# A change to a kernel

A Trainium2 kernel in raw Bass. Each change is traced through the code before it is run; then its result is given, and at the end why.

## The inputs

The reference program's inputs, by name, type and shape:

~~~text
x: float32 [4, 512, 512]
ctx_2048: float32 [4, 64, 512]
mask_BxSxS2_ff0: float32 [4, 512, 64]
g_xattn: float32 [2]
g_ffn: float32 [2]
L0_xattn_wq: float32 [512, 2048]
L0_xattn_wk: float32 [512, 512]
L0_xattn_wv: float32 [512, 512]
L0_xattn_wo: float32 [2048, 512]
L0_xattn_wk_ctx: float32 [512, 512]
L0_xattn_wv_ctx: float32 [512, 512]
L0_xattn_q_norm_w: float32 [128]
L0_xattn_k_norm_w: float32 [128]
L0_ffn_gate_w: float32 [16, 512]
L0_ffn_w_gate: float32 [16, 512, 352]
L0_ffn_w_up: float32 [16, 512, 352]
L0_ffn_w_down: float32 [16, 352, 512]
L0_ffn_sw_gate: float32 [512, 704]
L0_ffn_sw_up: float32 [512, 704]
L0_ffn_sw_down: float32 [704, 512]
L1_xattn_wq: float32 [512, 512]
L1_xattn_bq: float32 [512]
L1_xattn_wk: float32 [512, 512]
L1_xattn_bk: float32 [512]
L1_xattn_wv: float32 [512, 512]
L1_xattn_bv: float32 [512]
L1_xattn_wo: float32 [512, 512]
L1_xattn_bo: float32 [512]
L1_ffn_w1: float32 [2048, 512]
L1_ffn_g1: float32 [512]
L1_ffn_w2: float32 [2048, 512]
L1_ffn_g2: float32 [512]
L1_ffn_w3: float32 [512, 2048]
L1_ffn_g3: float32 [2048]
~~~

## The kernel

This version passes the check below. Parts that the changes do not touch are left out, as marked.

~~~python
from contextlib import ExitStack
import numpy as np
import concourse.bass as bass
from concourse import mybir
F32 = mybir.dt.float32
F32R = mybir.dt.float32r
BF16 = mybir.dt.bfloat16
F16 = mybir.dt.float16
I32 = mybir.dt.int32
ALU = mybir.AluOpType
ACT = mybir.ActivationFunctionType
AX = mybir.AxisListType
P = 128
B = 4
L = 512
D = 512
KD = D // P
NT = B * L // P
BT = L // P
T = 64
HD = 128
KVH = 4
GH = 4
KEYS = T + L
E = 16
TOPK = 4
I = 352
IS = 704
# ... lines 29 to 40 left out
class Chain:
    def __init__(self, eng, sem):
        self.eng, self.sem, self.before, self.count = eng, sem, 0, 0
    def base(self, before):
        self.before, self.count = before, 0
# ... lines 46 to 48 left out
    def order(self):
        self.eng.wait_ge(self.sem, self.before + self.count)
class Scope:
# ... lines 52 to 57 left out
    def sb(self, name, shape, dt=F32):
        return self.ctx.enter_context(self.nc.sbuf_tensor(f"{self.stage}_{name}", shape, dt))
    def ps(self, name, shape, dt=F32):
        return self.ctx.enter_context(self.nc.psum_tensor(f"{self.stage}_{name}", shape, dt))
    def sem(self, name):
        self.sems.append(self.nc.alloc_semaphore(f"{self.stage}_{name}"))
        return self.sems[-1]
def hold(eng):
    eng.nop(nofuse=True)
def mm3(pe, out, lhs_hi, lhs_lo, rhs_hi, rhs_lo, first, last):
    pe.matmul(out, lhs_hi, rhs_lo, start=first, stop=False)
    pe.matmul(out, lhs_lo, rhs_hi, start=False, stop=False)
    return pe.matmul(out, lhs_hi, rhs_hi, start=False, stop=last)
def attention0_stage(nc, x, ident, tri, gates, xT, xh, xl, next_weights, next_loaded, xn_dram, x_in, ctx_in, wq_in, wk_in, wv_in, wo_in, wkc_in, wvc_in, qw_in, kw_in, g_xattn, g_ffn,
                     consts, kctx_dram, vctx_dram, ffn_in, tern_dram, total_dram, mean):
    PE_ORDER = {"last": "W0 W1 W2 W3 R0 P0 P1 V0 R1 P2 V1 P3 V2 R2 P4 V3 R3 V4", -3: "Z0 Z1 R0 R1 R2 R3 C0 C1",
                -2: "k0 k1 q0 q1 H0 q2 q3 H1",
                -1: "k0 k1 G0 K T R q0 q1 q2 q3",
                "first": "S0 S1 k0 k1 G1 S2 R q0 S3 q1 K T q2 q3",
                0: "S0 W0 W1 S1 W2 W3 P0 k0 k1 S2 R P1 V0 q0 P2 V1 S3 P3 K V2 q1 T P4 V3 q2 V4 q3",
                1: "S0 W0 W1 S1 W2 W3 P0 k0 k1 S2 R P1 V0 S3 K q0 T V1 q1 q2 q3",
# ... lines 79 to 94 stand in the diff
    BEGIN, END = -3, SLOTS + 2
# ... lines 96 to 101 stand in the diff
    AHEAD = {"S": 0, "W": -2, "k": 2, "P": -1, "V": -1, "K": 1, "T": 1, "q": 2, "R": 5}
    def steps(order, s):
        kind = s if s < 0 else "first" if s == 0 else "last" if s == SLOTS else s % BT
# ... lines 105 to 113 left out
    def bank_order(firsts):
        taken = []
        for s in range(BEGIN, END):
            for name, i in steps(PE_ORDER, s):
# ... lines 118 to 124 left out
                elif live(s, AHEAD[name]):
                    taken.append((name, s + AHEAD[name], i))
        return {use: (n % 2, taken[n - 2] if n > 1 else None) for n, use in enumerate(taken)}
    A_USE = bank_order("WkVqCG")
    TR_USE = bank_order("PKTZRH")
# ... lines 130 to 146 left out
    def tile(t):
        return t + 1
    def opened(t):
        return t + 2
    def batch(t):
        return t // BT + 1
    def head(h):
        return lambda t: GH * t + h + 1
    def turn(kt):
        return lambda t: 14 * (t // BT) + (0, 2, 5, 9)[t % BT] + kt + 1
# ... lines 157 to 160 left out
    def until(eng, sem, count, t, m):
        if m is not None:
            assert count(t) > 0
            eng.wait_ge(sem, count(t) + (count(t + PERIOD) - count(t)) * m)
        elif count(t) > 0:
            eng.wait_ge(sem, count(t))
    def keys(t):
        return T + P * (t % BT + 1)
    def par(t):
        return t // BT % 2
    with ExitStack() as ctx:
        s_ = Scope(nc, ctx, "a0")
# ... lines 173 to 175 left out
        wkvh = s_.sb("wkvh", [P, KD, 2 * HD], F32R)
        wkvl = s_.sb("wkvl", [P, KD, 2 * HD], F32R)
        cw = {n: s_.sb(f"cos_{n}", [P, BT, HD]) for n in "qk"}
        sw = {n: s_.sb(f"sin_{n}", [P, BT, 2, HD // 2]) for n in "qk"}
        kw = s_.sb("kw", [P, HD])
        causal = s_.sb("causal", [P, P], BF16)
# ... lines 182 to 199 stand in the diff
        ssc, msc, src = (s_.sb(n, [P, 2, KVH]) for n in ("ssc", "msc", "src"))
        nmax, rs, rec = (s_.sb(n, [P, 2, GH]) for n in ("nmax", "rs", "rec"))
        pw = s_.sb("pw", [P, 2, 512])
# ... lines 203 to 207 left out
        wrow = sq[:].rearrange("p h d -> p (h d)")[:, 0:2 * HD].rearrange("p (j d) -> p j d", j=2)
        ctx_raw = qa[:].rearrange("p u h d -> p (u h d)")[:, 0:2 * D].rearrange("p (t d) -> p t d", t=2)
        wkv = pw[:].rearrange("p u n -> p (u n)").rearrange("p (k a n) -> p k a n", k=KD, a=2)
        even, odd = (pr[u][:].rearrange("p h n -> p (h n)") for u in range(2))
# ... lines 212 to 224 stand in the diff
        TR = s_.ps("TR", [P, 2, 512])
        A = s_.ps("A", [P, 2, 512])
        ctx_loaded, tab_loaded, raw_loaded = s_.sem("ctx_loaded"), s_.sem("tab_loaded"), s_.sem("raw_loaded")
# ... lines 228 to 231 left out
        late_ready = s_.sem("late_ready")
        ident_loaded, causal_loaded, gates_loaded, tri_loaded = (s_.sem(n) for n in ("ident_loaded", "causal_loaded", "gates_loaded", "tri_loaded"))
        x_loaded = [s_.sem(f"x_loaded{b}") for b in range(B)]
        x_stats, x_var, x_rstd, xn_ready, xn_turned, xT_ready, gates_ready = (s_.sem(n) for n in (
            "x_stats", "x_var", "x_rstd", "xn_ready", "xn_turned", "xT_ready", "gates_ready"))
        whi_ready, wlo_ready, xhi_ready, xlo_ready = (s_.sem(n) for n in ("whi_ready", "wlo_ready", "xhi_ready", "xlo_ready"))
        s_full, o_full, wo_full, q_full, kv_full, ck_full, cv_full = (s_.sem(n) for n in (
            "s_full", "o_full", "wo_full", "q_full", "kv_full", "ck_full", "cv_full"))
# ... lines 240 to 245 stand in the diff
        ck_sq, ck_sum, ck_done, ck_ms, ck_rs, ck_ready, ck_copied, cv_copied = (s_.sem(n) for n in (
            "ck_sq", "ck_sum", "ck_done", "ck_ms", "ck_rs", "ck_ready", "ck_copied", "cv_copied"))
        ck_stored, cv_stored, ck_loaded, cv_loaded = (s_.sem(n) for n in ("ck_stored", "cv_stored", "ck_loaded", "cv_loaded"))
# ... lines 249 to 256 left out
        SPLIT = KEYS // 2
# ... lines 258 to 260 left out
        def tok(t):
            return slice(t % PERIOD * P, (t % PERIOD + 1) * P)
        def key_cols(t):
# ... lines 264 to 269 stand in the diff
                def load_pair(g, dst, first_in, second_in, sem):
                    for a, src in enumerate((first_in, second_in)):
                        sp.dma_start(dst[:, :, a], src[:, bass.ds(g * HD, HD)].rearrange("(k p) n -> p k n", p=P)).then_inc(sem, 16)
                def load_q(g):
                    sp.dma_start(raw[:], wq_in[:, bass.ds(g * GH * HD, GH * HD)].rearrange("(k p) n -> p k n", p=P)).then_inc(raw_loaded, 16)
                def load_o(g):
                    sp.dma_start(raw[:], wo_in[bass.ds(g * GH * HD, GH * HD), :].rearrange("(k p) n -> p k n", p=P)).then_inc(raw_loaded, 16)
# ... lines 277 to 282 left out
                def store_tern(n):
                    sp.dma_start(tern_piece(n // FFN_PIECES, n % FFN_PIECES), tern[:, n % 2]).then_inc(tern_stored[n % 2], 16)
                def load_x(b):
# ... lines 286 to 295 stand in the diff
                def store_values(c):
                    sp.wait_ge(cv_copied, c + 1)
                    sp.dma_start(vctx_dram[c * P:(c + 1) * P], vc[:, c]).then_inc(cv_stored, 16)
# ... lines 299 to 308 left out
                sp.dma_start(causal_in, consts["causal"]).then_inc(causal_loaded, 16)
                for k in range(KD):
                    sp.dma_start(wvc[k], wvc_in[k * P:(k + 1) * P]).then_inc(wvc_loaded, 16)
                sp.dma_start(graw[:, :, 0], g_xattn.partition_broadcast(P), allow_slow_non_contiguous=True).then_inc(gates_loaded, 16)
                sp.dma_start(graw[:, :, 1], g_ffn.partition_broadcast(P), allow_slow_non_contiguous=True).then_inc(gates_loaded, 16)
                for b in range(1, B):
# ... lines 315 to 322 left out
                load_piece(0)
                load_piece(1)
# ... lines 325 to 330 stand in the diff
                sp.wait_ge(cv_stored, 32)
                for s in range(SLOTS):
# ... lines 333 to 340 stand in the diff
                        if s % PERIOD == 3:
                            sp.wait_ge(wlo_ready, 8 * g)
# ... lines 343 to 363 left out
                    if s == NEXT_WEIGHTS_SLOT:
                        sp.wait_ge(xlo_ready, s + 4)
                        for j, (src, pieces) in enumerate(zip(next_weights, ([(0, IS)], [(IS // P * P, IS), (0, IS // P * P)]))):
                            for k in range(KD):
                                at = L + j * IS
                                for lo, hi in pieces:
                                    sp.dma_start(xT[:, k, at:at + hi - lo], src[k * P:(k + 1) * P, lo:hi]).then_inc(next_loaded[j][k], 16)
# ... lines 371 to 388 left out
            def _(act):
                act.wait_ge(ident_loaded, 16)
                act.activation(ident_b[:], ident[:], ACT.Copy).then_inc(half_ready, 1)
                def do(name, i, s, m):
                    if name == "z":
                        act.wait_ge(ctx_turned, i + 1)
                        act.activation(ctxT[i], TR[:, TR_USE["Z", i, 0][0]].rearrange("p (k t) -> p k t", k=KD),
                                       ACT.Copy).then_inc(ctx_copied, 1)
                    if name == "r" and s < SLOTS and row(s, 5, i) is not None:
                        t = row(s, 5, i)
                        act.wait_ge(xn_turned, t + 1)
                        act.activation(xT[:, :, tok(t)], TR[:, TR_USE["R", t, 0][0]].rearrange("p (k t) -> p k t", k=KD),
                                       ACT.Copy).then_inc(xT_ready, 1)
                    if name == "u" and (s == BEGIN or s % PERIOD == PERIOD - 3):
                        t = 0 if s == BEGIN else s + 3
                        if live(t, 0):
                            act.wait_ge(wkv_loaded, 32 * (t // PERIOD + 1))
                            until(act, kv_full, tile, t - 1, m)
                            act.activation(wkvh[:], wkv.rearrange("p k a n -> p k (a n)"), ACT.Copy).then_inc(kvh_ready, 1)
                    if name == "c":
# ... lines 409 to 411 left out
                        act.activation(csq, A[:, A_USE["C", i, 0][0]].rearrange("p (h d) -> p h d", h=KVH), ACT.Square).then_inc(ck_sq, 1)
                    if name == "h":
                        act.wait_ge(ck_turned, i + 1)
                        act.activation(kcT[:, i], TR[:, TR_USE["H", i, 0][0]].rearrange("p (h n) -> p h n", h=KVH), ACT.Copy).then_inc(ck_copied, 1)
                    if name == "d":
                        act.wait_ge(cv_full, i + 1)
                        act.activation(vc[:, i], A[:, A_USE["G", i, 0][0]], ACT.Copy).then_inc(cv_copied, 1)
# ... lines 419 to 425 stand in the diff
                    if name == "L" and s == SLOTS:
                        act.wait_ge(xT_ready, PERIOD + BT)
                        for k in (0, 2):
                            act.activation(xh[:, k:k + 2], xT[:, k:k + 2, 0:L], ACT.Copy).then_inc(xh_ready, 1)
                    if name == "w" and (s == BEGIN or s % PERIOD in (1, PERIOD - 2)):
                        part = 1 if s % PERIOD == 1 else 0
                        t = 0 if s == BEGIN else s + (2, -1)[part]
                        if live(t, 0):
                            until(act, raw_loaded, loads(part), t, m)
                            until(act, (q_full, wo_full)[part], (tile, opened)[part], t - 1, m)
                            for k in range(KD):
                                act.activation(whi[:, part, k], raw[:, k], ACT.Copy).then_inc(whi_ready, 1)
# ... lines 438 to 441 left out
                    if name == "x" and live(s, 3):
# ... lines 443 to 446 left out
                        act.activation(xch[:, t % 2], xT[:, :, tok(t)], ACT.Copy).then_inc(xhi_ready, 1)
                    if name == "e" and live(s, 0):
# ... lines 449 to 454 left out
                    if name == "n" and live(s, 0):
                        h = ACT_HEAD
                        until(act, s_rec, head(h), s, m)
                        act.activation(pr[s % 2][:, h, 0:keys(s)], pr[s % 2][:, h, 0:keys(s)], ACT.Copy,
                                       scale=rec[:, s % 2, h:h + 1]).then_inc(p_act, 1)
                    if name == "g" and live(s, -1):
                        t = s - 1
# ... lines 462 to 471 stand in the diff
                        act.activation(oth[:], A[:, A_USE["V", t, 0][0]], ACT.Copy).then_inc(o_hi, 1)
                    if name == "k" and live(s, 1):
                        t = s + 1
                        until(act, k_turned, tile, t, m)
                        act.activation(kT_hi[:, par(t), key_cols(t)], TR[:, TR_USE["K", t, 0][0], 0:P], ACT.Copy).then_inc(kT_ready, 1)
                    if name == "t" and live(s, 1):
                        t = s + 1
                        until(act, q_turned, tile, t, m)
                        act.activation(qT_hi, TR[:, TR_USE["T", t, 0][0]], ACT.Copy).then_inc(qT_ready, 1)
                    if name == "v" and live(s, 2):
                        t = s + 2
                        bank = A[:, A_USE["k", t, 0][0]]
# ... lines 484 to 491 stand in the diff
                        if t == 0:
                            act.wait_ge(tab_ready, TABLES)
                        act.activation(sq[:, 0:GH], A[:, A_USE["q", t, 0][0]].rearrange("p (h d) -> p h d", h=GH),
                                       ACT.Square).then_inc(q_sq, 1)
                walk(act, ACT_ORDER, do)
            @block.vector
# ... lines 498 to 509 stand in the diff
                        if t >= PERIOD:
                            ve.wait_ge(wo_done, SLOTS - PERIOD + t - PERIOD + 1)
# ... lines 512 to 518 left out
                    if name == "X" and row(s, 5, i) is not None:
# ... lines 520 to 526 left out
                        ve.tensor_scalar(xn[:, u], x[:, t % PERIOD], mv[:, u, 0:1], rstd[:, u:u + 1], ALU.subtract, ALU.mult).then_inc(xn_ready, 1)
                    if name == "r":
# ... lines 529 to 531 left out
                        ve.tensor_copy(xT[:, :, tok(t)], S[:, i].rearrange("p (k t) -> p k t", k=KD)).then_inc(xT_ready, 1)
                    if name == "L" and s == SLOTS + 1:
                        for n, k in enumerate((0, 2)):
                            ve.wait_ge(xh_ready, n + 1)
                            ve.tensor_tensor(xl[:, k:k + 2], xT[:, k:k + 2, 0:L], xh[:, k:k + 2].bitcast(F32), ALU.subtract).then_inc(xl_ready, 1)
                    if name == "b":
                        ve.wait_ge(kw_loaded, 16)
                        ve.tensor_scalar(kw[:], wrow[:, 1], float(np.sqrt(np.float32(HD))), None, ALU.mult).then_inc(tab_ready, 1)
                        ve.wait_ge(tab_ready, 3)
                    if name == "u":
                        ve.wait_ge(kvh_ready, 1)
                        ve.tensor_tensor(wkvl[:], wkv.rearrange("p k a n -> p k (a n)"), wkvh[:].bitcast(F32), ALU.subtract).then_inc(kvl_ready, 1)
                    if name == "w":
# ... lines 545 to 547 left out
                        ve.tensor_tensor(cw[q][:], cw["q"][:], wr.unsqueeze(1).broadcast_to([P, BT, HD]), ALU.mult).then_inc(tab_ready, 1)
                        swapped = wr.rearrange("p (s d) -> p s d", s=2)[:, ::-1, :].unsqueeze(1).broadcast_to([P, BT, 2, HD // 2])
                        ve.tensor_tensor(sw[q][:], sw["q"][:], swapped, ALU.mult).then_inc(tab_ready, 1)
                        if i == 1:
                            ve.wait_ge(causal_loaded, 16)
                            ve.tensor_copy(causal[:], causal_in).then_inc(tab_ready, 1)
                            ve.wait_ge(tab_ready, TABLES)
                    if name == "c":
                        ve.wait_ge(ck_sq, i + 1)
                        ve.tensor_reduce(ssc[:, i], csq, AX.X, ALU.add).then_inc(ck_sum, 1)
                        ve.tensor_tensor(kc[:, i], A[:, A_USE["C", i, 0][0]].rearrange("p (h d) -> p h d", h=KVH),
                                         kw[:].unsqueeze(1).broadcast_to([P, KVH, HD]), ALU.mult).then_inc(ck_done, 1)
                    if name == "M" and live(s, 0):
                        until(ve, s_full, head(i), s, m)
                        ve.tensor_reduce(nmax[:, s % 2, i:i + 1], pair(s, i), AX.X, ALU.max, negate=True).then_inc(s_max, 1)
                    if name == "j" and s == TOTAL_SLOT and i == 0:
                        ve.wait_ge(piece_used, PIECES)
                        ve.tensor_reduce(thr[:], sabs[:].rearrange("p (j o) -> p j o", j=3), AX.X, ALU.add).then_inc(total_ready, 1)
                    if name == "j" and s == TOTAL_SLOT + 1 and i == 0:
                        ve.wait_ge(total_loaded, 16)
                        ve.tensor_reduce(mean[:], pw[:, 0, 0:3 * P].rearrange("p (q j) -> p j q", j=3), AX.X, ALU.add).then_inc(mean_ready, 1)
# ... lines 569 to 574 left out
                    if name == "j" and (s, i) in TERNS:
# ... lines 576 to 583 left out
                        ve.scalar_tensor_tensor(tern[:, u], pw[:, u], thr[:, j:j + 1], below, ALU.is_gt, ALU.subtract).then_inc(piece_used, 1)
                    if name == "N" and live(s, 0):
# ... lines 586 to 589 left out
                            ve.tensor_scalar(pr[s % 2][:, i, 0:keys(s)], pr[s % 2][:, i, 0:keys(s)], rec[:, s % 2, i:i + 1], None,
                                             ALU.mult).then_inc(p_dve, 1)
# ... lines 592 to 598 stand in the diff
                        until(ve, kT_ready, tile, t, m)
                        ve.tensor_tensor(kT_lo[:, par(t), key_cols(t)], TR[:, TR_USE["K", t, 0][0], 0:P], kT_hi[:, par(t), key_cols(t)].bitcast(F32),
                                         ALU.subtract).then_inc(kT_lo_ready, 1)
                    if name == "t" and live(s, 1) and i == 0:
                        t = s + 1
                        until(ve, qT_ready, tile, t, m)
                        ve.tensor_tensor(qT_lo, TR[:, TR_USE["T", t, 0][0]], qT_hi.bitcast(F32), ALU.subtract).then_inc(qT_lo_ready, 1)
                    if name == "D" and live(s, -2):
# ... lines 607 to 611 left out
                        ve.scalar_tensor_tensor(xi, A[:, A_USE["W", t, 0][0]], gates[:, 0:1], xi, ALU.mult, ALU.add).then_inc(wo_done, 1)
                    if name == "B" and live(s, -1):
                        t = s - 1
                        until(ve, o_hi, tile, t, m)
                        ve.tensor_tensor(otl[:], A[:, A_USE["V", t, 0][0]], oth[:].bitcast(F32), ALU.subtract).then_inc(o_lo, 1)
                    if name == "v" and live(s, 2):
                        t = s + 2
                        bank = A[:, A_USE["k", t, 0][0]]
                        until(ve, kv_act, tile, t, m)
                        ve.tensor_tensor(qa[:, t % 2, GH], bank[:, 0:HD], cw["k"][:, t % BT], ALU.mult)
                        until(ve, q_add, tile, t - 2, m)
                        ve.tensor_tensor(qb[:, t % 2, GH].rearrange("p (s d) -> p s d", s=2),
                                         bank[:, 0:HD].rearrange("p (s d) -> p s d", s=2)[:, ::-1, :],
                                         sw["k"][:, t % BT], ALU.mult).then_inc(kv_done, 1)
                    if name == "E" and live(s, 2):
# ... lines 627 to 629 left out
                        ve.tensor_reduce(ssq[:, t % 2], sq[:], AX.X, ALU.add).then_inc(q_sum, 1)
# ... lines 631 to 633 left out
                        ve.tensor_tensor(qb[:, t % 2, 0:GH].rearrange("p h (s d) -> p h s d", s=2),
                                         bank.rearrange("p (h s d) -> p h s d", h=GH, s=2)[:, :, ::-1, :],
                                         sw["q"][:, t % BT:t % BT + 1].broadcast_to([P, GH, 2, HD // 2]), ALU.mult).then_inc(q_rot, 1)
                walk(ve, DVE_ORDER, do)
            @block.gpsimd
            def _(pool):
                pool.wait_ge(tab_ready, 2)
                def do(name, i, s, m):
# ... lines 642 to 645 left out
                    if name == "w" and (s == BEGIN or s % PERIOD in (1, PERIOD - 2)):
                        part = 1 if s % PERIOD == 1 else 0
                        t = 0 if s == BEGIN else s + (2, -1)[part]
                        if live(t, 0):
                            for k in range(KD):
                                until(pool, whi_ready, chunk(part, k), t, m)
                                pool.tensor_tensor(wlo[:, part, k], raw[:, k], whi[:, part, k].bitcast(F32),
                                                   ALU.subtract).then_inc(wlo_ready, 1)
                    if name == "x" and live(s, 3):
                        t = s + 3
                        until(pool, xhi_ready, tile, t, m)
                        pool.tensor_tensor(xcl[:, t % 2], xT[:, :, tok(t)], xch[:, t % 2].bitcast(F32), ALU.subtract).then_inc(xlo_ready, 1)
# ... lines 658 to 674 left out
                    if name == "u" and s % PERIOD == PERIOD - 3:
                        t = s + 3
                        if live(t, 0):
                            pool.wait_ge(kvh_ready, t // PERIOD + 1)
                            pool.tensor_tensor(wkvl[:], wkv.rearrange("p k a n -> p k (a n)"), wkvh[:].bitcast(F32), ALU.subtract).then_inc(kvl_ready, 1)
                    if name == "c":
                        pool.wait_ge(ck_sum, i + 1)
                        pool.tensor_tensor(msc[:, i], ssc[:, i], heps[:, 0:KVH], ALU.add).then_inc(ck_ms, 1)
                        pool.wait_ge(ck_ms, i + 1)
                        pool.tensor_tensor(src[:, i], msc[:, i], mhalf[:, 0:KVH], ALU.pow).then_inc(ck_rs, 1)
                        pool.wait_ge(ck_done, i + 1)
                        pool.wait_ge(ck_rs, i + 1)
                        pool.tensor_tensor(kc[:, i], kc[:, i], src[:, i].unsqueeze(2).broadcast_to([P, KVH, HD]), ALU.mult).then_inc(ck_ready, 1)
                walk(pool, POOL_ORDER, do)
            @block.tensor
            def _(pe):
# ... lines 691 to 693 left out
                def bank_of_A(name, t, s, m):
                    bank, before = A_USE[name, t, 0]
                    if before is not None:
                        sem, count = {"W": (wo_done, tile), "V": (o_lo, tile), "q": (q_rot, tile), "k": (kv_done, tile),
                                      "C": (ck_done, tile), "G": (cv_copied, tile)}[before[0]]
                        until(pe, sem, count, before[1], m)
                    return A[:, bank]
# ... lines 701 to 707 stand in the diff
                def do(name, i, s, m):
                    if name == "Z":
                        pe.wait_ge(ctx_loaded, 16)
# ... lines 711 to 721 left out
                    if name == "G":
                        pe.wait_ge(wvc_loaded, 16 * KD)
                        bank = bank_of_A("G", i, s, m)
                        for k in range(KD):
                            last = pe.matmul(bank, ctxT[i][:, k], wvc[k], start=k == 0, stop=k == KD - 1)
                        last.then_inc(cv_full, 1)
                    if name == "H":
                        pe.wait_ge(ck_ready, i + 1)
                        bank = bank_of_TR("H", i, 0, s, m)
                        for h in range(KVH):
                            last = pe.transpose(bank[:, h * P:(h + 1) * P], kc[:, i, h], ident[:])
                        last.then_inc(ck_turned, 1)
                    if name == "R" and row(s, 5, i) is not None:
                        t = row(s, 5, i)
                        pe.wait_ge(xn_ready, t + 1)
                        if s == SLOTS:
                            pe.wait_ge(s_exp, GH * SLOTS)
# ... lines 739 to 772 left out
                    if name == "k":
# ... lines 774 to 779 left out
                        for k in (2 * i, 2 * i + 1):
                            last = mm3(pe, bank, xch[:, t % 2, k], xcl[:, t % 2, k], wkvh[:, k], wkvl[:, k], k == 0, k == KD - 1)
                        if i == 1:
                            last.then_inc(kv_full, 1)
                    if name == "q":
# ... lines 785 to 788 left out
                        last = mm3(pe, A[:, A_USE["q", t, 0][0]], xch[:, t % 2, i], xcl[:, t % 2, i], whi[:, 0, i], wlo[:, 0, i],
# ... lines 790 to 792 left out
                    if name == "P":
# ... lines 794 to 798 left out
                        for h in range(GH):
                            if last_block(t, i):
                                last = pe.transpose(bank[0:T, h * P:(h + 1) * P], pr[t % 2][:, h, i * P:i * P + T], ident[:])
                            else:
                                last = pe.transpose(bank[:, h * P:(h + 1) * P], pr[t % 2][:, h, i * P:(i + 1) * P], ident[:])
                        last.then_inc(p_turned, 1)
# ... lines 805 to 822 stand in the diff
                        pe.transpose(bank[:, 0:P], qa[:, t % 2, GH], ident[:]).then_inc(k_turned, 1)
                    if name == "T":
                        until(pe, q_ready, tile, t, m)
                        bank = bank_of_TR("T", t, 0, s, m)
                        for h in range(GH):
# ... lines 828 to 830 left out
def ffn0_front_stage(nc, x, ident, tri, gates, xT, xh, xl, w_loaded, gate_in, consts, sd_in, ex_raw, ex_loaded, ex_weights,
# ... lines 832 to 845 left out
    with ExitStack() as ctx:
# ... lines 847 to 886 left out
        DN = s.ps("DN", [P, 2, 512])
# ... lines 888 to 899 left out
        flat = lambda t: t[:].rearrange("p t e -> p (t e)")
        def late(t):
# ... lines 902 to 906 left out
        def weight_pieces():
            first = [(0, 0, slice(0, P))] + [(0, k, slice(0, IS)) for k in range(1, KD)] + [(0, 0, slice(P, IS))]
# ... lines 909 to 913 left out
        with nc.Block() as block:
# ... lines 915 to 952 left out
            def _(pe):
                def turn(i):
                    pe.wait_ge(xn_ready, i - BT + 1)
                    if i >= BT + 2:
                        pe.wait_ge(copied, i - BT - 1)
                    for k in range(KD):
                        last = pe.transpose(DN[:, i % 2, k * P:(k + 1) * P], ring[:, i % RING, k * P:(k + 1) * P], ident[:])
                    last.then_inc(turned, 1)
# ... lines 961 to 1313 left out
def experts_stage(nc, ident, xn_dram, y_dram, y_stored, wg_in, wu_in, wd_in, raw, loaded, ids, slot_weight, xg, gathered, eo, added, load_next,
# ... lines 1315 to 1322 left out
    with ExitStack() as ctx:
        s = Scope(nc, ctx, "e")
        whi, wlo, xgh, xgl, sil, midh, midl = homes["sbuf"]
        TR, GUP, MID, DN = homes["psum"]
# ... lines 1327 to 1357 left out
        with nc.Block() as block:
# ... lines 1359 to 1416 left out
            def _(pe):
                def turn(e):
                    pe.wait_ge(gathered[e % 2], 16 * NS * (e // 2 + 1))
                    if e >= 1:
                        pe.wait_ge(x_lo, e)
                    for t in range(NS):
                        for k in range(KD):
                            last = pe.transpose(TR[:, t, k * P:(k + 1) * P], xg[:, e % 2, t, k * P:(k + 1) * P], ident[:])
                    last.then_inc(x_turned, 1)
# ... lines 1426 to 1697 left out
def attention1_ffn1_homes(nc, kept, right, sb):
    def at_right(name, shape, dt=F32):
        return right.enter_context(nc.sbuf_tensor(name, shape, dt, side="right"))
# ... lines 1701 to 1731 left out
def attention1_ffn1_stage(nc, x, x_loaded, ident, gates, wT, sq, bq, gsw, gbo, mask, kbd, vbd, g12, g3, w12T, w3T, at, out, prefetch, homes):
    PE_ORDER = "S0 U0 P0 Q0 P1 V0 K0 T0 V1 Y0"
    ACT_ORDER = "q0 t0 i0 t1 c0 v0 k0 e0 O0"
    DVE_ORDER = "D0 o0 M0 b0 x0 N0 Y0 m0"
# ... lines 1736 to 1792 left out
    with ExitStack() as ctx:
        s_ = Scope(nc, ctx, "af")
        (cx, xq, xqT, qs, qT, p, pT, o, oq, oqT, y, floor, vbias, stats, mv, var, root, unroot, rec, sx, pm, inv, reco, so) = (homes[n] for n in (
            "cx xq xqT qs qT p pT o oq oqT y floor vbias stats mv var root unroot rec sx pm inv reco so").split())
# ... lines 1797 to 1810 left out
        p_turned, p_copied, o_full, o_ready, oq_ready, oq_turned, oq_copied, y_full, y_ready = (s_.sem(n) for n in (
# ... lines 1812 to 2064 left out
                        ve.tensor_scalar(f_xqT[:, u].rearrange("p k t -> p (k t)"), f_TB[later(TB_USE["T", s, 0])][:], BIG, None,
                                         ALU.subtract).then_inc(f_xq_copied, 1)
# ... lines 2067 to 2231 left out
def build(nc, a, consts, out):
    with ExitStack() as ctx:
        def sb(scope, name, shape, dt=F32):
            return scope.enter_context(nc.sbuf_tensor(name, shape, dt))
# ... lines 2236 to 2242 left out
        kctx_dram = nc.dram_tensor("ctx_keys", (KVH, HD, B * T), F32).ap()
        vctx_dram = nc.dram_tensor("ctx_values", (B * T, KVH * HD), F32).ap()
# ... lines 2245 to 2247 left out
        with nc.sbuf_tensor("expert_out", OUT, F32, side="right") as eo, nc.sbuf_tensor("expert_raw", RAW, F32, side="right") as raw:
            pass
        rows = ctx.enter_context(ExitStack())
        xT = rows.enter_context(nc.sbuf_tensor("xT", [P, KD, B * L], F32, side="right"))
        xh, xl = (rows.enter_context(nc.sbuf_tensor(q, [P, KD, L], F32R, side="right")) for q in ("xh", "xl"))
# ... lines 2253 to 2262 left out
        with ExitStack() as layer:
# ... lines 2264 to 2285 left out
            bridge.enter_context(nc.sbuf_tensor("expert_out_kept", OUT, F32, side="right"))
            bridge.enter_context(nc.sbuf_tensor("expert_raw_kept", RAW, F32, side="right"))
            with ExitStack() as experts:
# ... lines 2289 to 2293 left out
                psum = [experts.enter_context(nc.psum_tensor(f"e_{q}", shape, F32)) for q, shape in (
# ... lines 2295 to 2305 left out
        with ExitStack() as weights:
# ... lines 2307 to 2310 left out
            g3 = weights.enter_context(nc.sbuf_tensor("g3", [P, F1], F32, side="right"))
# ... lines 2312 to 2360 left out
~~~

## The check

Each version is built for the chip and then run in the instruction-level simulator with its race detector on. The run must end, and the outputs must be finite and agree with the reference within bounds. A version can fail by a data race, a semaphore race, a deadlock, NaN or inf, wrong values, a read of memory that it has not written, or a refusal by the build. The simulator fills memory that was never written with NaN and refuses most reads of bytes that still belong to an earlier tile.

## Change 1, to the kernel above

~~~diff
--- before.py
+++ after.py
@@ -79,16 +79,16 @@
                 2: "S0 W0 W1 S1 W2 W3 P0 k0 k1 S2 R P1 V0 q0 S3 P2 V1 K q1 T V2 q2 q3",
                 3: "S0 W0 W1 S1 W2 W3 P0 k0 k1 S2 R P1 V0 q0 P2 V1 S3 P3 K V2 q1 T V3 q2 q3"}
     ACT_ORDER = {"last": "g0 g1 g2 g3 g4 o L", -3: "z0 z1 r0 r1 r2 r3 x u w c0",
-                 -2: "c1 x v h0 f h1",
-                 -1: "x v d0 k t r f l y",
-                 "first": "x e0 e1 v d1 r e2 n e3 k t f",
-                 0: "x e0 j0 e1 g0 j1 v e2 r g1 n g2 j2 e3 g3 k t g4 o f",
-                 1: "x e0 j0 e1 g0 j1 v u e2 r g1 n w j2 e3 k t o f",
-                 2: "w x e0 j0 e1 g0 j1 v e2 r g1 n j2 e3 g2 k t o f",
-                 3: "x e0 l j0 e1 g0 j1 v e2 r g1 n g2 j2 e3 g3 k t o f"}
-    DVE_SLOT = "M0 M1 N0 L D X l v M2 N1 N2 j0 j1 M3 N3 k t B E A"
-    DVE_ORDER = {"last": "A0 A1 X0 D X1 r0 A2 X2 r1 A3 X3 r2 r3 B", -3: "A0 A1 X0 A2 X1 A3 X2 X3 b u c0 w0 c1 w1", -2: "v A E", -1: "z v X k t E A l", "first": DVE_SLOT,
-                 0: DVE_SLOT, 1: DVE_SLOT, 2: "M0 M1 N0 L D X v M2 N1 N2 j0 M3 N3 k t j1 B E A", 3: DVE_SLOT}
+                 -2: "c1 x v h0 f h1 V",
+                 -1: "x v d0 k t r f l V y",
+                 "first": "x e0 e1 v d1 r V e2 n e3 k t f",
+                 0: "x e0 j0 e1 g0 j1 v e2 r V g1 n g2 j2 e3 g3 k t g4 o f",
+                 1: "x e0 j0 e1 g0 j1 v u e2 r V g1 n w j2 e3 k t o f",
+                 2: "w x e0 j0 e1 g0 j1 v e2 r V g1 n j2 e3 g2 k t o f",
+                 3: "x e0 l j0 e1 g0 j1 v e2 r V g1 n g2 j2 e3 g3 k t o f"}
+    DVE_SLOT = "M0 M1 N0 L D G0 X l v M2 N1 G1 N2 V j0 G2 M3 G3 N3 k t j1 G4 B E A"
+    DVE_ORDER = {"last": "A0 A1 X0 D X1 r0 A2 X2 r1 A3 X3 r2 r3 B", -3: "A0 A1 X0 A2 X1 A3 X2 X3 b u c0 w0 c1 w1", -2: "v A E V", -1: "v X k t E A l V", "first": DVE_SLOT,
+                 0: DVE_SLOT, 1: DVE_SLOT, 2: "M0 M1 N0 L D G0 X v M2 N1 G1 N2 V j0 M3 G2 N3 k t j1 B E A", 3: DVE_SLOT}
     POOL_ORDER = {"last": "r0 r1 r2 r3", -3: "r0 r1 r2 r3 x w c0", -2: "x c1 r", -1: "q x r", "first": "x q p0 p1 r",
                   0: "x q p0 p1 r", 1: "x q p0 u p1 w r", 2: "w q x p0 p1 r", 3: "x q p0 p1 r"}
     SLOTS, PERIOD = KVH * B * BT, B * BT
@@ -96,6 +96,7 @@
     NEXT_WEIGHTS_SLOT = SLOTS - 5
     TABLES = 8
     NH = GH + 1
+    VRING, BLOCKS = 8, BT + 1
     ACT_HEAD, DVE_HEAD = 2, 3
     def live(s, ahead):
         return 0 <= s + ahead < SLOTS
@@ -182,18 +183,21 @@
         ident_b = s_.sb("ident_b", [P, P], BF16)
         xch = s_.sb("xch", [P, 2, KD, P], F32R)
         xcl = s_.sb("xcl", [P, 2, KD, P], F32R)
-        vf = s_.sb("vf", [P, 2, BT + 1, HD])
+        v_hi = s_.sb("v_hi", [P, VRING, HD], F32R)
+        v_raw = s_.sb("v_raw", [P, 3, HD])
+        kc_in = s_.sb("kc_in", [P, T])
         xn = s_.sb("xn", [P, 2, D])
         stats, mv = s_.sb("stats", [P, 2, 6]), s_.sb("mv", [P, 2, 2])
         veps, rstd = s_.sb("veps", [P, 2]), s_.sb("rstd", [P, 2])
         graw = s_.sb("graw", [P, 2, 2])
-        kT = s_.sb("kT", [P, 2, KEYS])
+        kT_hi = s_.sb("kT_hi", [P, 2, KEYS], F32R)
         qa = s_.sb("qa", [P, 2, NH, HD])
         qb = s_.sb("qb", [P, 2, NH, HD])
         sq = s_.sb("sq", [P, NH, HD])
-        qT = s_.sb("qT", [P, 2, GH * P])
+        qT_hi = s_.sb("qT_hi", [P, GH * P], F32R)[:]
+        late_hi = s_.sb("late_hi", [P, GH * T], F32R)[:]
         pr = [s_.sb("pr_even", [P, GH, KEYS - P]), s_.sb("pr_odd", [P, GH, KEYS])]
-        pT = s_.sb("pT", [P, 2, GH * P])
+        pT_hi = s_.sb("pT_hi", [P, 2, GH * P], F32R)
         oth = s_.sb("oth", [P, GH * P], F32R)
         otl = s_.sb("otl", [P, GH * P], F32R)
         ssq, msq, srq = (s_.sb(n, [P, 2, NH]) for n in ("ssq", "msq", "srq"))
@@ -212,13 +216,14 @@
         ctxT = [home.rearrange("p (k n) -> p k n", k=KD) for home in (even[:, 0:D], tern[:].rearrange("p u n -> p (u n)").bitcast(F32))]
         csq = even[:, 2 * D:3 * D].rearrange("p (h d) -> p h d", h=KVH)
         wkc = odd[:, 0:KD * D].rearrange("p (k n) -> p k n", k=KD)
-        wvc = (pT[:, 0], pT[:, 1], vf[:, 1, 0:KVH].rearrange("p j d -> p (j d)"), kT[:, 1, 0:D])
-        q_and_late = qT
-        kc = q_and_late[:].rearrange("p t (h d) -> p t h d", h=KVH)
-        pT_late = q_and_late[:, 1, 0:GH * T]
-        causal_in = kT[:, 0, KEYS - P:KEYS]
-        (kT_hi, qT_hi), (kT_lo, qT_lo) = ((flat[:, 0:2 * KEYS].rearrange("p (u n) -> p u n", u=2), flat[:, 2 * KEYS:2 * KEYS + GH * P])
-                                          for flat in (home[:].rearrange("p k n -> p (k n)") for home in (xh, xl)))
+        wvc = [xT[:, k, 3 * L:3 * L + D] for k in range(KD)]
+        kc = xT[:, 0:2, 2 * L:2 * L + D].rearrange("p t (h d) -> p t h d", h=KVH)
+        causal_in = xT[:, 2, 2 * L:2 * L + P]
+        of_xh, of_xl = (home[:].rearrange("p k n -> p (k n)") for home in (xh, xl))
+        pT_lo = of_xh[:, 0:2 * GH * P].rearrange("p (u n) -> p u n", u=2)
+        v_lo = of_xh[:, 2 * GH * P:2 * GH * P + VRING * HD].rearrange("p (j d) -> p j d", j=VRING)
+        kT_lo = of_xl[:, 0:2 * KEYS].rearrange("p (u n) -> p u n", u=2)
+        qT_lo, late_lo = of_xl[:, 2 * KEYS:2 * KEYS + GH * P], of_xl[:, 2 * KEYS + GH * P:2 * KEYS + GH * P + GH * T]
         kcT = odd[:, 0:2 * D].rearrange("p (t h n) -> p t h n", t=2, h=KVH)
         vc = odd[:, 2 * D:4 * D].rearrange("p (t n) -> p t n", t=2)
         S = s_.ps("S", [P, 4, 512])
@@ -240,6 +245,7 @@
         p_turned, q_turned, k_turned, ck_turned = (s_.sem(n) for n in ("p_turned", "q_turned", "k_turned", "ck_turned"))
         s_max, s_exp, s_rec, p_act, p_dve, p_pool = (s_.sem(n) for n in ("s_max", "s_exp", "s_rec", "p_act", "p_dve", "p_pool"))
         pT_ready, o_hi, o_lo, wo_done = (s_.sem(n) for n in ("pT_ready", "o_hi", "o_lo", "wo_done"))
+        pT_lo_ready, v_hi_ready, v_lo_ready = (s_.sem(n) for n in ("pT_lo_ready", "v_hi_ready", "v_lo_ready"))
         qT_ready, kT_ready = s_.sem("qT_ready"), s_.sem("kT_ready")
         qT_lo_ready, kT_lo_ready, ckT_ready, ckT_lo_ready = (s_.sem(n) for n in ("qT_lo_ready", "kT_lo_ready", "ckT_ready", "ckT_lo_ready"))
         kv_act, kv_done = s_.sem("kv_act"), s_.sem("kv_done")
@@ -264,6 +270,12 @@
             return slice(T + t % BT * P, T + (t % BT + 1) * P)
         def last_block(t, i):
             return i == t % BT + 1
+        def block_at(t, i):
+            return BLOCKS * (t // BT) + i
+        def upper_half(ap):
+            return ap.rearrange("p (h q) -> p h q", h=GH)[:, :, T:P]
+        def by_head(ap):
+            return ap.rearrange("p (h q) -> p h q", h=GH)
         with nc.Block() as block:
             @block.sync
             def _(sp):
@@ -286,10 +298,10 @@
                     sp.dma_start(x[:, b * BT:(b + 1) * BT], x_in[b].rearrange("(t p) d -> p t d", p=P)).then_inc(x_loaded[b], 16)
                 def load_keys(n):
                     rows_of = slice(n % B * T, (n % B + 1) * T)
-                    sp.dma_start(kT[:, n % 2, 0:T], kctx_dram[n // B, :, rows_of]).then_inc(ck_loaded, 16)
+                    sp.dma_start(kc_in[:], kctx_dram[n // B, :, rows_of]).then_inc(ck_loaded, 16)
                 def load_values(n):
                     rows_of = slice(n % B * T, (n % B + 1) * T)
-                    sp.dma_start(vf[0:T, n % 2, 0], vctx_dram[rows_of, n // B * HD:(n // B + 1) * HD]).then_inc(cv_loaded, 16)
+                    sp.dma_start(v_raw[0:T, BLOCKS * n % 3], vctx_dram[rows_of, n // B * HD:(n // B + 1) * HD]).then_inc(cv_loaded, 16)
                 def store_keys(c):
                     sp.wait_ge(ck_copied, c + 1)
                     sp.dma_start(kctx_dram.rearrange("h d n -> d h n")[:, :, c * P:(c + 1) * P], kcT[:, c]).then_inc(ck_stored, 16)
@@ -325,6 +337,7 @@
                 store_keys(1)
                 store_values(0)
                 sp.wait_ge(cv_stored, 16)
+                sp.wait_ge(late_ready, 1)
                 load_values(0)
                 store_values(1)
                 sp.wait_ge(ck_stored, 32)
@@ -333,8 +346,8 @@
                     g = s // PERIOD + 1
                     if s % BT == 1 and live(s, BT - 1):
                         t = batch_next(s)
-                        if t >= 2 * BT:
-                            sp.wait_ge(o_full, tile(t - BT - 1))
+                        sp.wait_ge(ckT_lo_ready, t // BT)
+                        sp.wait_ge(v_lo_ready, block_at(t, 0) - 2)
                         load_keys(t // BT)
                         load_values(t // BT)
                     if g < KVH:
@@ -419,7 +432,7 @@
                     if name == "l" and live(s, 1):
                         t = s + 1
                         act.wait_ge(ck_loaded, 16 * batch(t))
-                        act.activation(kT_hi[:, par(t), 0:T], kT[:, par(t), 0:T], ACT.Copy).then_inc(ckT_ready, 1)
+                        act.activation(kT_hi[:, par(t), 0:T], kc_in[:], ACT.Copy).then_inc(ckT_ready, 1)
                     if name == "y":
                         act.wait_ge(gates_loaded, 32)
                         act.activation(gates[:], graw[:].rearrange("p l s -> p (l s)"), ACT.Tanh).then_inc(gates_ready, 1)
@@ -462,10 +475,9 @@
                         until(act, p_turned, turn(i), t, m)
                         bank = TR[:, TR_USE["P", t, i][0]]
                         if last_block(t, i):
-                            act.activation(pT_late[0:T].rearrange("p (h q) -> p h q", h=GH), bank[0:T].rearrange("p (h q) -> p h q", h=GH)[:, :, T:P],
-                                           ACT.Copy).then_inc(pT_ready, 1)
+                            act.activation(by_head(late_hi[0:T]), upper_half(bank[0:T]), ACT.Copy).then_inc(pT_ready, 1)
                         else:
-                            act.activation(pT[:, i % 2], bank, ACT.Copy).then_inc(pT_ready, 1)
+                            act.activation(pT_hi[:, i % 2], bank, ACT.Copy).then_inc(pT_ready, 1)
                     if name == "o" and live(s, -1):
                         t = s - 1
                         until(act, o_full, tile, t, m)
@@ -484,8 +496,21 @@
                         until(act, kv_full, tile, t, m)
                         until(act, q_sum, tile, t - 1, m)
                         act.activation(sq[:, GH], bank[:, 0:HD], ACT.Square)
-                        act.activation(vf[T:P, par(t), t % BT], bank[0:T, HD:2 * HD], ACT.Copy)
-                        act.activation(vf[0:T, par(t), t % BT + 1], bank[T:P, HD:2 * HD], ACT.Copy).then_inc(kv_act, 1)
+                        j = block_at(t, t % BT)
+                        if j > 1:
+                            act.wait_ge(v_lo_ready, j - 1)
+                        act.activation(v_raw[T:P, j % 3], bank[0:T, HD:2 * HD], ACT.Copy)
+                        act.activation(v_raw[0:T, (j + 1) % 3], bank[T:P, HD:2 * HD], ACT.Copy).then_inc(kv_act, 1)
+                    if name == "V" and live(s, 2):
+                        t = s + 2
+                        until(act, kv_act, tile, t, m)
+                        if t % BT == 0:
+                            act.wait_ge(cv_loaded, 16 * batch(t))
+                        for i in (t % BT, BT) if t % BT == BT - 1 else (t % BT,):
+                            j = block_at(t, i)
+                            if j >= VRING:
+                                act.wait_ge(o_full, tile(BT * ((j - VRING) // BLOCKS) + BT - 1))
+                            act.activation(v_hi[:, j % VRING], v_raw[:, j % 3], ACT.Copy).then_inc(v_hi_ready, 1)
                     if name == "f" and live(s, 2):
                         t = s + 2
                         until(act, q_full, tile, t, m)
@@ -498,12 +523,26 @@
             def _(ve):
                 ve.memset(mhalf[:], -0.5).then_inc(tab_ready, 1)
                 ve.memset(heps[:], HD * 1e-6).then_inc(tab_ready, 1)
-                for u in range(2):
-                    ve.memset(vf[T:P, u, BT], 0.0).then_inc(late_ready, 1)
+                ve.memset(v_raw[:], 0.0).then_inc(late_ready, 1)
+                for late in (late_hi, late_lo):
+                    ve.memset(late[T:P].bitcast(F32), 0.0).then_inc(late_ready, 1)
                 def do(name, i, s, m):
-                    if name == "z":
-                        ve.wait_ge(ck_turned, 2)
-                        ve.memset(pT_late, 0.0).then_inc(late_ready, 1)
+                    if name == "G" and live(s, -1) and i <= (s - 1) % BT + 1:
+                        t = s - 1
+                        until(ve, pT_ready, turn(i), t, m)
+                        bank = TR[:, TR_USE["P", t, i][0]]
+                        if last_block(t, i):
+                            ve.tensor_tensor(by_head(late_lo[0:T]), upper_half(bank[0:T]), by_head(late_hi[0:T]).bitcast(F32),
+                                             ALU.subtract).then_inc(pT_lo_ready, 1)
+                        else:
+                            ve.tensor_tensor(pT_lo[:, i % 2], bank, pT_hi[:, i % 2].bitcast(F32), ALU.subtract).then_inc(pT_lo_ready, 1)
+                    if name == "V" and live(s, 2):
+                        t = s + 2
+                        for i in (t % BT, BT) if t % BT == BT - 1 else (t % BT,):
+                            j = block_at(t, i)
+                            ve.wait_ge(v_hi_ready, j + 1)
+                            ve.tensor_tensor(v_lo[:, j % VRING], v_raw[:, j % 3], v_hi[:, j % VRING].bitcast(F32),
+                                             ALU.subtract).then_inc(v_lo_ready, 1)
                     if name == "A" and row(s, 6, i) is not None:
                         t = row(s, 6, i)
                         u = t % 2
@@ -592,7 +631,7 @@
                     if name == "l" and live(s, 1) and (s + 1) % BT == 0:
                         t = s + 1
                         ve.wait_ge(ckT_ready, batch(t))
-                        ve.tensor_tensor(kT_lo[:, par(t), 0:T], kT[:, par(t), 0:T], kT_hi[:, par(t), 0:T].bitcast(F32),
+                        ve.tensor_tensor(kT_lo[:, par(t), 0:T], kc_in[:], kT_hi[:, par(t), 0:T].bitcast(F32),
                                          ALU.subtract).then_inc(ckT_lo_ready, 1)
                     if name == "k" and live(s, 1):
                         t = s + 1
@@ -701,7 +740,7 @@
                 def bank_of_TR(name, t, i, s, m):
                     bank, before = TR_USE[name, t, i]
                     if before is not None:
-                        sem, count = {"P": (pT_ready, turn(before[2])), "T": (qT_lo_ready, tile), "K": (kT_lo_ready, tile),
+                        sem, count = {"P": (pT_lo_ready, turn(before[2])), "T": (qT_lo_ready, tile), "K": (kT_lo_ready, tile),
                                       "Z": (ctx_copied, tile), "R": (xT_ready, tile), "H": (ck_copied, tile)}[before[0]]
                         until(pe, sem, count, before[1], m)
                     return TR[:, bank]
@@ -805,18 +844,15 @@
                     if name == "V":
                         if i == 0:
                             bank_of_A("V", t, s, m)
-                            until(pe, kv_done, tile, t + 1 if t % BT < BT - 1 else t, m)
+                            pe.wait_ge(v_lo_ready, block_at(t, t % BT + 1) + 1)
                             if t == 0:
                                 pe.wait_ge(late_ready, 3)
-                            if t % BT == 0:
-                                until(pe, cv_loaded, lambda v: 16 * batch(v), t, m)
-                        until(pe, pT_ready, turn(i), t, m)
-                        bank = A[:, A_USE["V", t, 0][0]]
+                        until(pe, pT_lo_ready, turn(i), t, m)
+                        bank, j = A[:, A_USE["V", t, 0][0]], block_at(t, i) % VRING
                         if last_block(t, i):
-                            pe.matmul(bank.rearrange("p (h q) -> p h q", h=GH)[:, :, T:P], vf[:, par(t), i],
-                                      pT_late.rearrange("p (h q) -> p h q", h=GH), start=False, stop=True).then_inc(o_full, 1)
+                            mm3(pe, upper_half(bank), v_hi[:, j], v_lo[:, j], by_head(late_hi), by_head(late_lo), False, True).then_inc(o_full, 1)
                         else:
-                            pe.matmul(bank, vf[:, par(t), i], pT[:, i % 2], start=i == 0, stop=False)
+                            mm3(pe, bank, v_hi[:, j], v_lo[:, j], pT_hi[:, i % 2], pT_lo[:, i % 2], i == 0, False)
                     if name == "K":
                         until(pe, q_ready, tile, t, m)
                         bank = bank_of_TR("K", t, 0, s, m)
~~~

### Trace

1. The diff, hunk by hunk.
 - Schedules: `V` enters ACT_ORDER in -2, -1, first and 0..3. `V` and `G0..G4` enter DVE_ORDER, and `z` leaves -1.
 - Constants: `VRING, BLOCKS = 8, 5`.
 - SBUF: `vf`, `kT`, `qT`, `pT` give way to `v_hi`, `v_raw` (3 slots), `kc_in`, `kT_hi`, `qT_hi`, `late_hi`, `pT_hi`. The low parts go into `xh`/`xl`, and `wvc`, `kc`, `causal_in` into `xT`.
 - Semaphores: `pT_lo_ready`, `v_hi_ready`, `v_lo_ready`.
 - SP: the destinations and waits of `load_keys`/`load_values`, and a wait on `late_ready`.
 - ACT: `l`, `g`, `v`, and new `V`.
 - DVE: memsets, new `G` and `V`, and `l`.
 - PE: the release of a P bank in TR, and V as three matmuls.

2. Space. Bytes per partition removed: vf 5120, kT 4608, qT 4096, pT 4096, in all 17920. Added: v_hi 4096, v_raw 1536, kc_in 256, kT_hi 4608, qT_hi 2048, late_hi 1024, pT_hi 4096, in all 17664. The printed allocations shrink by 256. Inside `xh` (2048 elements): 1024 for pT_lo plus 1024 for v_lo, exactly full. Inside `xl`: 1152 + 512 + 256 = 1920. Both fit.

3. Does the three-slot `v_raw` overwrite a live block? ACT `v` at tile t has j = 5·(t//4) + t%4 and writes slots j%3 and (j+1)%3.
 - t=0: slots 0 and 1. t=1: slots 1 and 2.
 - t=2: slots 2 and 0, after `act.wait_ge(v_lo_ready, j - 1)` = 1, so block 0 is consumed.
 - t=4: j=5, slots 2 and 0, after count 4, so blocks 2 and 3 are consumed.
 - `load_values(1)` targets slot 2 after `v_lo_ready` ≥ 3, so block 2 is consumed.
 The rewrites are ordered. Block 4's upper half may hold an older finite block, but rows T:P of `late_hi` and `late_lo` are memset to zero and only rows 0:T are rewritten, so the product is zero.

4. Does the ring of eight in `v_hi` hold? j=8 comes at t=7, slot 5, and waits for `o_full` ≥ tile(3) = 4, which PE reaches in slot 4. j=13 comes at t=11, slot 9, and waits for tile(7), reached in slot 8. j=18 comes at t=15, slot 13, and waits for tile(11), reached in slot 12. DVE writes `v_lo` only after `v_hi_ready` j+1, so it inherits that order. Closed.

5. Can `pT_hi[:, 0]` be rewritten under PE? ACT `g2` waits for `p_turned` of P2, and PE issues P2 after V0. The Trainium skill's TensorE page says matmuls start and complete in program order, so V0 has finished. DVE `G2` follows `pT_ready` and inherits this.

6. PSUM bank of P: ACT reads it, DVE `G` reads it after `pT_ready`, and PE refills it after `pT_lo_ready`. No two engines meet in the bank.

7. First trip of ACT `V`. In slot -2 the order is `"c1 x v h0 f h1 V"`. `live(-2, 2)` holds, t = 0, and `t % BT == 0`, so ACT executes `act.wait_ge(cv_loaded, 16 * batch(t))`, which is 16. Who increments `cv_loaded`? Only `load_values(n)`. The first is `load_values(0)` on SP, which stands behind `store_values(0)` and `sp.wait_ge(cv_stored, 16)`.

8. `store_values(0)` begins with `sp.wait_ge(cv_copied, c + 1)`, which is 1. `cv_copied` is incremented by ACT's `d`: `act.activation(vc[:, i], A[...], ACT.Copy).then_inc(cv_copied, 1)`. Where does `d0` stand? In ACT's slot -1, `"x v d0 k t r f l V y"`, after slot -2's `V`. Its operand comes from PE's G0, also in slot -1.

9. The circle: ACT is held in `V` of slot -2 for `cv_loaded`; SP is held in `store_values(0)` for `cv_copied`; `cv_copied` needs `d0`, which ACT issues later. ACT instructions execute in queue order (the Trainium skill's PSUM page calls the ScalarE queue strict FIFO), and a wait stands in that stream. `steps` takes `kind = s` for s < 0, so slot -2 does use this string. The old code left `cv_loaded` to PE's V0 for tile 0 in slot 1, after `d0`; that wait is removed here. No printed line breaks the circle.

10. The last trip of `G`. Slot 64 uses `"last"`, whose DVE string `"A0 A1 X0 D X1 r0 A2 X2 r1 A3 X3 r2 r3 B"` has no `G`. PE's `"last"` still runs P0..P4 and V0..V4 for tile 63. Its V0 waits for `pT_lo_ready` ≥ turn(0)(63) = 14·15 + 9 + 0 + 1 = 220. Tiles 0..62 give 15·14 + 2 + 3 + 4 = 219 increments. Slot 65 uses kind 1, which lists `G`, but `live(65, -1)` is false. So a second stop lies there: the 220th increment never comes.

11. Remaining places.
 - `late_ready` gets three increments, all from DVE in order, so SP's wait for 1 names the `v_raw` memset and PE's wait for 3 names the last.
 - `kc_in` is refilled after `ckT_lo_ready` ≥ t//4, when both of its readers are done.
 - ACT's `L` rewrites `xh` after `o` has waited for tile 63's `o_full`.
 - The lines holding `walk` and the rest of `steps` are left out; nothing printed moves `d0` ahead of `V`.

12. Weighing. Two stops are certain on every schedule, and no race or bad read turned up in the printed lines. The first one met is in slot -2, where ACT, through SP, waits on its own later instruction; the missing `G` at tile 63 would stop the run even past that. The forecast is a deadlock.

Verdict before the run: it deadlocks (chance of passing: 3 in 100).

### Result

The version deadlocked.

~~~text
DeadlockException: Deadlock detected!
simulate(): machine quiescent with 14 timeline(s) still parked — deadlock:
  Core 0: ACT waits for SP, SP waits for ACT.
  Core 0: ACT is stuck at I-489 (Activation, kernel.py:513): a0_cv_loaded (Sem184) is 0 and must be >= 16. SP I-89 (DMACopy, kernel.py:304) would add 16, but comes 2 instructions after I-86, where SP is stuck; 15 more instructions would add to it.
  Core 0: SP is stuck at I-86 (DMACopy, kernel.py:310): a0_cv_copied (Sem180) is 0 and must be >= 1. ACT I-499 (Activation, kernel.py:431) would add 
~~~

## Trying a fix

Steps 7 to 9 found this fault: ACT at I-489 needs `a0_cv_loaded` at 16, while SP at I-86 needs `a0_cv_copied` from ACT's later I-499, `d0`. Block 0 must be split after `d0`. Step 10's missing `G` in the last slot needs mending too.

~~~diff
--- before.py
+++ after.py
@@ -80,5 +80,5 @@
                 3: "S0 W0 W1 S1 W2 W3 P0 k0 k1 S2 R P1 V0 q0 P2 V1 S3 P3 K V2 q1 T V3 q2 q3"}
     ACT_ORDER = {"last": "g0 g1 g2 g3 g4 o L", -3: "z0 z1 r0 r1 r2 r3 x u w c0",
-                 -2: "c1 x v h0 f h1 V",
+                 -2: "c1 x v h0 f h1",
                  -1: "x v d0 k t r f l V y",
                  "first": "x e0 e1 v d1 r V e2 n e3 k t f",
@@ -88,5 +88,5 @@
                  3: "x e0 l j0 e1 g0 j1 v e2 r V g1 n g2 j2 e3 g3 k t o f"}
     DVE_SLOT = "M0 M1 N0 L D G0 X l v M2 N1 G1 N2 V j0 G2 M3 G3 N3 k t j1 G4 B E A"
-    DVE_ORDER = {"last": "A0 A1 X0 D X1 r0 A2 X2 r1 A3 X3 r2 r3 B", -3: "A0 A1 X0 A2 X1 A3 X2 X3 b u c0 w0 c1 w1", -2: "v A E V", -1: "v X k t E A l V", "first": DVE_SLOT,
+    DVE_ORDER = {"last": "A0 A1 X0 D X1 r0 G0 A2 X2 G1 r1 A3 X3 G2 r2 G3 G4 r3 B", -3: "A0 A1 X0 A2 X1 A3 X2 X3 b u c0 w0 c1 w1", -2: "v A E", -1: "v X k t E A l V", "first": DVE_SLOT,
                  0: DVE_SLOT, 1: DVE_SLOT, 2: "M0 M1 N0 L D G0 X v M2 N1 G1 N2 V j0 M3 G2 N3 k t j1 B E A", 3: DVE_SLOT}
     POOL_ORDER = {"last": "r0 r1 r2 r3", -3: "r0 r1 r2 r3 x w c0", -2: "x c1 r", -1: "q x r", "first": "x q p0 p1 r",
@@ -273,4 +273,8 @@
         def block_at(t, i):
             return BLOCKS * (t // BT) + i
+        def value_blocks(t):
+            if t == 1:
+                return (0, 1)
+            return (t % BT, BT) if t % BT == BT - 1 else (t % BT,)
         def upper_half(ap):
             return ap.rearrange("p (h q) -> p h q", h=GH)[:, :, T:P]
@@ -505,7 +509,7 @@
                         t = s + 2
                         until(act, kv_act, tile, t, m)
-                        if t % BT == 0:
+                        if 0 in value_blocks(t):
                             act.wait_ge(cv_loaded, 16 * batch(t))
-                        for i in (t % BT, BT) if t % BT == BT - 1 else (t % BT,):
+                        for i in value_blocks(t):
                             j = block_at(t, i)
                             if j >= VRING:
@@ -539,5 +543,5 @@
                     if name == "V" and live(s, 2):
                         t = s + 2
-                        for i in (t % BT, BT) if t % BT == BT - 1 else (t % BT,):
+                        for i in value_blocks(t):
                             j = block_at(t, i)
                             ve.wait_ge(v_hi_ready, j + 1)
~~~

In slot -1, `V` now splits blocks 0 and 1 after `d0`, and both are ready before `v` of tile 2 reuses slot 0 of `v_raw`. Moving DVE's `V` as well keeps DVE free for `k` and `t`. `G0` to `G4` raise `pT_lo_ready` from 219 to 224, each before the `r` that PE reaches only behind it. The waits in left-out lines of the last slot, or a race so far hidden, remain the main risk. Chance of passing: 76 in 100.

The patched version passed the check.

The run confirms that both stops are gone together; the new order of `V` and the added `G0` to `G4` were not tested apart. It was not run on a chip. The patch cures the fault and gives up only the split of block 0 in slot -2. One phrase of the forecast is false for `G4`, "each before the `r` that PE reaches only behind it": PE reaches `R3` behind `V3`, which needs `G3`. ACT's `v` of tile 2 waits for `v_lo_ready` at 1, which covers block 0. That is enough, because it writes slots 2 and 0 of `v_raw` and block 1 lies in slot 1.

## Why change 1 failed

The rule is one of program order, read from the code: a wait may not stand ahead, on its own engine's queue, of the instruction that the awaited semaphore depends on. The kernel before the change kept the tile 0 wait for `cv_loaded` on PE, in `V0` of slot 1, where it could not block `d0`.

The second rule concerns the drain slot: a wait needs its full count there too, so `G` has to run for tile 63 in "last". Before the change PE waited there for `pT_ready`, which ACT's `g0` to `g4` supply.

A chip would hang too: the Trainium skill's PSUM page calls the ScalarE queue strict FIFO, and its page on debugging hangs lists unsatisfiable semaphore waits. Not run on a chip.

The trace in hindsight. The forecast was right, and by the real cause. Steps 7 to 9 decided it, and they hold.

Recounted: 17920 and 17664 bytes, ring waits 4, tile(7) and tile(11), 220 wanted against 219 given.

Step 10's second stop, the missing `G` for tile 63, was not reached in the failing run, so its message does not test it. The code supports it, and the patched version adds `G0` to `G4` to DVE's "last"; no run left them out after the first stop was mended. The pass also agrees with steps 3 to 6. Step 11 noted that `walk` and part of `steps` are left out.

To carry over. When a wait moves from one engine to another in a hand-ordered schedule, follow the semaphore back through each queue and check that no producer stands later on the waiting engine. When a new per-tile step is added, count its increments through the drain slot as well.
